# A change to a kernel

A Trainium2 kernel in Tile. Each change is traced through the code before it is run; then its result is given, and at the end why.

## The inputs

The reference program's inputs, by name, type and shape:

~~~text
x: float32 [2, 1024, 256]
cond_2048: float32 [2, 512]
cond_1024: float32 [2, 256]
mask_BxS_ik0: int32 [2, 1024]
mask_BxS_ff1: float32 [2, 1024]
L0_cond_ln_g: float32 [256]
L0_cond_ln_b: float32 [256]
L0_cond_ada_w: float32 [768, 512]
L0_cond_ada_b: float32 [768]
L0_cond_in_proj_w: float32 [1024, 256]
L0_cond_conv_w: float32 [512, 4]
L0_cond_conv_b: float32 [512]
L0_cond_x_proj_w: float32 [96, 512]
L0_cond_dt_proj_w: float32 [512, 64]
L0_cond_dt_proj_b: float32 [512]
L0_cond_A_log: float32 [512, 16]
L0_cond_D_param: float32 [512]
L0_cond_out_proj_w: float32 [256, 512]
L1_cond_norm1_g: float32 [256]
L1_cond_norm1_b: float32 [256]
L1_cond_norm2_g: float32 [256]
L1_cond_norm2_b: float32 [256]
L1_cond_Wx: float32 [512, 256]
L1_cond_bx: float32 [512]
L1_cond_Wz: float32 [512, 256]
L1_cond_bz: float32 [512]
L1_cond_Wf: float32 [256, 512]
L1_cond_bf: float32 [256]
L1_cond_Wada: float32 [768, 512]
L1_cond_bada: float32 [768]
L1_cond_Wc1: float32 [512, 512]
L1_cond_bc1: float32 [512]
L1_cond_Wc2: float32 [512, 512]
L1_cond_bc2: float32 [512]
L1_cond_Wdbc1: float32 [96, 512]
L1_cond_Wdt1: float32 [512, 64]
L1_cond_bdt1: float32 [512]
L1_cond_Alog1: float32 [512, 16]
L1_cond_Dp1: float32 [512]
L1_cond_Wdbc2: float32 [96, 512]
L1_cond_Wdt2: float32 [512, 64]
L1_cond_bdt2: float32 [512]
L1_cond_Alog2: float32 [512, 16]
L1_cond_Dp2: float32 [512]
L2_cond_norm_scale: float32 [256]
L2_cond_norm_bias: float32 [256]
L2_cond_Wq: float32 [256, 256]
L2_cond_bq: float32 [256]
L2_cond_Wk: float32 [256, 256]
L2_cond_bk: float32 [256]
L2_cond_Wv: float32 [256, 256]
L2_cond_bv: float32 [256]
L2_cond_film_emb_W: float32 [512, 512]
L2_cond_film_emb_b: float32 [512]
L2_cond_film_norm_scale: float32 [256]
L2_cond_film_norm_bias: float32 [256]
L2_cond_film_out_W: float32 [256, 256]
L2_cond_film_out_b: float32 [256]
L3_cond_norm_w: float32 [256]
L3_cond_norm_b: float32 [256]
L3_cond_q_w: float32 [256, 256]
L3_cond_q_b: float32 [256]
L3_cond_k_w: float32 [256, 256]
L3_cond_k_b: float32 [256]
L3_cond_v_w: float32 [256, 256]
L3_cond_v_b: float32 [256]
L3_cond_emb_w: float32 [512, 512]
L3_cond_emb_b: float32 [512]
L3_cond_sb_norm_w: float32 [256]
L3_cond_sb_norm_b: float32 [256]
L3_cond_out_w: float32 [256, 256]
L3_cond_out_b: float32 [256]
~~~

## The kernel

This version passes the check below. Parts that the changes do not touch are left out, as marked.

~~~python
from contextlib import ExitStack
import concourse.bass as bass
import concourse.tile as tile
from concourse import mybir
from concourse._compat import with_exitstack
from concourse.bass import ts
from concourse.bass_utils import run_bass_kernel_spmd
from concourse.masks import make_identity
F32 = mybir.dt.float32
I32 = mybir.dt.int32
AF = mybir.ActivationFunctionType
ALU = mybir.AluOpType
AX = mybir.AxisListType
B, T, D, DI, N, R = 2, 1024, 256, 512, 16, 64
H, DH = 16, 16
P = 128
NT = T // P
NS, DS = 4, 32
# ... lines 19 to 25 stand in the diff
for _name, _n in (
    ("ln_g0", 2), ("ln_b0", 2), ("ada_b0", 4), ("conv_w", 16), ("conv_b", 4),
    ("dt_b0", 4), ("D0", 4), ("Alog0", 64),
    ("n2g", 2), ("n2b", 2), ("bx", 4), ("bz", 4), ("bc1", 4), ("bc2", 4),
    ("dt_b1", 4), ("dt_b2", 4), ("D1", 4), ("D2", 4), ("Alog1", 64), ("Alog2", 64),
    ("ng2", 2), ("nb2", 2), ("bk2", 2), ("bv2", 2), ("emb_b2", 4), ("fg2", 2), ("fb2", 2),
    ("ng3", 2), ("nb3", 2), ("bq3", 4), ("bk3", 4), ("emb_b3", 4), ("fg3", 2), ("fb3", 2),
# ... lines 33 to 36 left out
_ROWS = {n: i for i, n in enumerate(("bf1", "bq2", "bo2", "bv3", "bo3"))}
@with_exitstack
def kernel_body(ctx: ExitStack, tc: tile.TileContext, a: dict, out: bass.AP):
    nc = tc.nc
    const = ctx.enter_context(tc.tile_pool(name="const", bufs=1))
    wp = ctx.enter_context(tc.tile_pool(name="wp", bufs=1))
    act = ctx.enter_context(tc.tile_pool(name="act", bufs=15))
    hbp = ctx.enter_context(tc.tile_pool(name="hbp", bufs=8))
    small = ctx.enter_context(tc.tile_pool(name="small", bufs=2))
    dram = ctx.enter_context(tc.tile_pool(name="dram", bufs=1, space=bass.MemoryType.DRAM))
    home = [act]
    def abuf(shape=(P, T), dtype=F32, pool=None):
        return (pool or home[0]).tile(list(shape), dtype, tag="act", name="act_t")
    psum = []
    def wide():
        return psum[-1].tile([P, T], F32, tag="dA", name="dA_t", bufs=2)
    def bank(tag=None):
        tag = tag or mode["bank"]
        return psum[-1].tile([P, 512], F32, tag=tag, name=f"{tag}_t", bufs=banks[tag])
    banks = {"bank": 2, "ys": 2, "av": 1, "sc": 6}
    mode = {"bank": "bank", "part": False, "least": 640}
    def hb():
        return hbp.tile([P, T], F32, tag="hb", name="hb_t")
    def dbuf(shape, name):
        return dram.tile(list(shape), F32, tag=name, name=name)
    work = [0]
    def mm(o, w, x, **kw):
        work[0] += x.shape[-1]
        nc.tensor.matmul(o, w, x, **kw)
# ... lines 66 to 71 stand in the diff
    nc.sync.dma_start(cT, a["condT"])
    mcol_i = const.tile([P, B * NT], I32, tag="mcol_i", name="mcol_i")
    nc.sync.dma_start(mcol_i, a["mask_i_cols"])
    ident = const.tile([P, P], F32, tag="ident", name="ident")
    make_identity(nc, ident)
# ... lines 77 to 84 left out
    blk3 = blk.rearrange("p (j i) -> p j i", i=DH)
    nc.gpsimd.affine_select(
        out=blk3, in_=blk3, compare_op=ALU.is_ge, fill=0.0, base=0,
        pattern=[[-DH, 8], [0, DH]], channel_multiplier=1,
    )
    nc.gpsimd.affine_select(
        out=blk3, in_=blk3, compare_op=ALU.is_ge, fill=0.0, base=DH - 1,
        pattern=[[DH, 8], [0, DH]], channel_multiplier=-1,
    )
    fold = const.tile([P, DS], F32, tag="fold", name="fold")
    nc.vector.tensor_reduce(fold, ident.rearrange("p (c n) -> p c n", n=NS), AX.X, ALU.add)
    keep = const.tile([P, B * NT], F32, tag="keep", name="keep")
    nc.vector.tensor_scalar(keep, mcol_i, 1.0, None, ALU.not_equal)
    def col(name, i=0, n=1):
        at, size = _COLS[name]
        assert i + n <= size
        return cols[:, at + i : at + i + n]
    def row(name):
        t = small.tile([P, D], F32, tag="row", name="row", bufs=1)
        nc.sync.dma_start(t, a["rows"][0, ts(_ROWS[name], D)].partition_broadcast(P))
        return t
    negA = []
    for i in range(3):
        t = const.tile([P, 64], F32, tag=f"negA{i}", name=f"negA{i}")
        nc.scalar.activation(t, col(f"Alog{i}", 0, 64), AF.Exp)
        nc.vector.tensor_scalar_mul(t, t, -1.0)
# ... lines 111 to 116 stand in the diff
        tiles = []
        for k in range(4):
            t = abuf((P, width))
            nc.sync.dma_start(t, a[name][ts(k, P), :width])
            tiles.append(t)
        return tiles
    def cond_cols(w, bias, n, aff):
        o = const.tile([P, n, B], F32, tag=f"cc_{bias}", name=f"cc_{bias}")
        ps = bank()
        for c in range(n):
            for k in range(4):
                mm(
                    ps[:, c * B : (c + 1) * B], w[k][:, ts(c, P)], sc[:, k, :],
# ... lines 130 to 132 left out
        nc.vector.tensor_tensor(
            o, ps[:, : n * B].rearrange("p (c b) -> p c b", b=B),
            col(bias, 0, n).unsqueeze(2).to_broadcast([P, n, B]), ALU.add,
        )
        cond[aff[-1]] = affine(o, *aff)
    def cond_rows(w, scb, brow, at, b, name, res):
        o = const.tile([P, D], F32, tag=name, name=name)
        ps = bank()
# ... lines 141 to 162 left out
    cond = {"gate1": [], "s1": [], "o1": []}
    def cond_first():
        w = load_k("ada_w0", 2 * D)
        for _ in cond_cols(w, "ada_b0", 4, (2, 0, "ln_g0", "ln_b0", "aff0")):
# ... lines 167 to 181 left out
    def cond_later():
# ... lines 183 to 190 left out
        for b in range(B):
# ... lines 192 to 194 left out
            yield from cond_rows(w, scb, brow, 2 * D, b, f"gate1_{b}", cond["gate1"])
            o, s = made
            t = small_t((P, 2, D), "t2", 1)[:, 0, :]
            nc.gpsimd.tensor_scalar(s, s, 1.0, None, ALU.add)
            nc.gpsimd.tensor_tensor(t, s, g1[:, 1, :], ALU.mult)
            nc.gpsimd.tensor_tensor(o, o, t, ALU.add)
            nc.gpsimd.tensor_tensor(s, s, g1[:, 0, :], ALU.mult)
            cond["s1"].append(s)
            cond["o1"].append(o)
            yield
    def cond_last():
        for i in (2, 3):
            w = load_k(f"emb_w{i}", 2 * D)
            yield 4 * T
            yield from cond_cols(
# ... lines 210 to 227 stand in the diff
    def pipe(*pairs):
        last = None
        for make, use in pairs:
            if last is not None:
                last[0](last[1])
                if mode["part"]:
                    yield
            last = (use, make())
            yield
        last[0](last[1])
        yield
    def stats(src, mv):
        for j in range(4):
            st = small_t((P, 6), "st", 4)
            nc.vector.bn_stats(st, src[:, j, :])
            nc.vector.bn_aggr(mv[:, j, :], st)
    def root(mv):
        r = small_t((P, mv.shape[1]), "rstd", 4)
        nc.scalar.activation(r, mv[:, :, 1], AF.Ln, bias=eps)
        nc.scalar.activation(r, r, AF.Exp, scale=-0.5)
# ... lines 248 to 256 left out
    def scaled(src, r, q):
        o = abuf((P, 4, D))
        for j in range(4):
            nc.scalar.activation(
                o[:, j, :], src[:, j, :], AF.Identity,
                bias=q[:, j : j + 1], scale=r[:, j : j + 1],
            )
        return o
    def normed(src, res):
# ... lines 266 to 273 left out
        for i, t in enumerate(src):
            res.append(scaled(t, r[:, ts(i, 4)], q[:, ts(i, 4)]))
            yield
    def silu(t):
        nc.scalar.activation(t, t, AF.Silu)
        nc.scalar.preload_act_table_set("natural_log_exp_and_others")
    def channels(src, dst, func, scale, bias, halves=(0, 1)):
        def turn(i, c):
            ps = bank()
            for j in range(4):
                flip(ps[:, ts(j, P)], src[halves.index(i)][:, j, ts(c, P)])
            return ps
        def take(i, c, ps):
            nc.scalar.activation(
                dst[c][:, ts(i, 512)], ps, AF.Identity, bias=bias(c), scale=scale(c)
            )
        yield from pipe(*(
            (lambda i=i, c=c: turn(i, c), lambda ps, i=i, c=c: take(i, c, ps))
            for i in halves for c in range(2)
        ))
        if func is AF.Silu:
            done = slice(512 * halves[0], 512 * halves[-1] + 512)
# ... lines 296 to 303 stand in the diff
                ps, w[k // 2][:, k % 2, ts(m, P)], src[k][:, ts(ch, 512)],
                start=(k == 0), stop=(k == n - 1),
            )
        return ps
    def projected(w, src, func, bias, res, keep=True, to=None, count=None):
        def take(m, ch, ps):
            if ch == 0:
                res.append(abuf())
            kw = {} if bias is None else {"bias": bias(m)}
            nc.scalar.activation(res[-1][:, ts(ch, 512)], ps, AF.Identity, **kw)
        def leave(m):
# ... lines 315 to 325 stand in the diff
            take(m, 0, ps)
            ps = project(w, src, m, 1)
            yield
            take(m, 1, ps)
            if m < 3:
                ps = project(w, src, m + 1, 0)
            if func is AF.Silu:
# ... lines 333 to 335 left out
    def by_position(w, src, t2, bias=None):
        ps = bank().rearrange("p (t d) -> p t d", t=2)
        n = len(src)
        for i in range(2):
            for k in range(n):
                mm(
                    ps[:, i, :], src[k][:, ts(2 * t2 + i, P)], w[:, k, :],
                    start=(k == 0), stop=(bias is None and k == n - 1),
                )
            if bias is not None:
                mm(ps[:, i, :], ones, bias[0:1, :], start=False, stop=True)
        return ps
    def twice(v, n=2):
        return v.unsqueeze(1).to_broadcast([P, n, D])
    def diag(v, name=None, out=None):
        t = small_t((P, P), name) if out is None else out
        nc.scalar.activation(t, ident, AF.Identity, scale=v)
        return t
    def ssm_inputs(key, u, w_xp, w_dt, dt_b, st):
        dbl = abuf((R + 2 * N, T))
        def low(ch):
            ps = bank()
            for k in range(4):
                mm(
                    ps[: R + 2 * N, :], w_xp[:, k, :], u[k][:, ts(ch, 512)],
                    start=(k == 0), stop=(k == 3),
                )
# ... lines 363 to 373 stand in the diff
            mm(ps, w_dt[:, ts(d, P)], dbl[:R, ts(ch, 512)], start=True, stop=True)
            return ps
        def parts(d, ch, ps, dt, dtu):
            nc.scalar.activation(dt[:, ts(ch, 512)], ps, AF.Abs, bias=col(dt_b, d))
            nc.scalar.activation(dtu[:, ts(ch, 512)], ps, AF.Relu, bias=col(dt_b, d))
        ps = high(0, 0)
        yield
        for d in range(4):
            dt, dtu = abuf(), abuf()
            parts(d, 0, ps, dt, dtu)
            ps = high(d, 1)
            yield
            parts(d, 1, ps, dt, dtu)
            yield
            nc.scalar.activation(dt, dt, AF.Exp, scale=-1.0)
            nc.scalar.activation(dt, dt, AF.Ln, bias=one)
            if d < 3:
# ... lines 391 to 410 stand in the diff
            o, xn, AF.Identity, lambda c: s0[:, c, b : b + 1], lambda c: o0[:, c, b : b + 1]
        )
        w_xp, w_dt = weight("xp_w0", 4, R + 2 * N), weight64("dt_w0")
# ... lines 414 to 420 stand in the diff
            def conv(ch):
                ps = bank()
                for j in range(4):
                    lag = j if ch == 0 else 0
                    mm(
# ... lines 426 to 429 left out
            def shifted(ch, ps):
                nc.scalar.activation(t[:, ts(ch, 512)], ps, AF.Identity, bias=col("conv_b", m))
            yield from pipe(
                (lambda: project(w_in[:1], xn, m, 0), lambda ps: nc.scalar.copy(xin[:, :512], ps)),
                (lambda: project(w_in[:1], xn, m, 1), lambda ps: nc.scalar.copy(xin[:, 512:], ps)),
                (lambda: conv(0), lambda ps: shifted(0, ps)),
# ... lines 436 to 454 stand in the diff
                wz, mz, AF.Identity, lambda m: col(f"bc{i}", m), z, True, st["u"]
# ... lines 456 to 469 stand in the diff
                nc.vector.tensor_tensor(v, v, twice(cond["s1"][b], 4), ALU.mult)
                nc.gpsimd.tensor_tensor(v, v, twice(cond["o1"][b], 4), ALU.add)
                yield
            o = []
            yield from normed(skip, o)
# ... lines 475 to 481 stand in the diff
                o, xn, AF.Identity, lambda c: col("n2g", c), lambda c: col("n2b", c)
            )
            yield from projected(
                w_z, xn, AF.Identity, lambda m: col("bz", m), mz
            )
            wz1 = way(1)
            st2["g"] = dbuf((DI, T), f"g1{b}")
            yield from projected(
                w_x, xn, AF.Silu, lambda m: col("bx", m), [], False, st2["g"], st2["gates"]
            )
            wz2.append(way(2))
            yield from one_way(1, st1, wz1)
        def second():
# ... lines 495 to 519 stand in the diff
            self.soon = []
            self.credit = 0
        def add(self, *steps):
            self.queue.extend(steps)
        def first(self, steps, slots):
            self.soon.append([slots, steps])
        def step(self):
            while self.queue:
                at = work[0]
                try:
                    least = next(self.queue[0])
                    return max(work[0] - at, least or mode["least"])
                except StopIteration:
# ... lines 533 to 538 stand in the diff
                    self.soon.remove(v)
                    self.queue.insert(0, v[1])
            self.credit = min(self.credit + columns, 2 * T)
            while self.queue and self.credit > 0:
# ... lines 543 to 548 stand in the diff
                self.step()
    behind = Behind()
    class Scan:
        def __init__(self, key, nA, Dp, rev, gate, add=None):
            self.st = {"key": key, "have": [], "gates": []}
            self.nA, self.Dp, self.rev, self.gate, self.add = nA, Dp, rev, gate, add
            self.bc = [[None] * NK, [None] * NK]
            self.sp, self.ys, self.rest = {}, {}, {}
        def load_bc(self, k):
            for w in range(2):
                t = bcp.tile([P, T], F32, tag="bc", name="bc")
                at = w * N + k * NS
                nc.sync.dma_start(
                    t,
                    self.st["bc"][at : at + NS, :].unsqueeze(0).to_broadcast([DS, NS, T]),
                )
                self.bc[w][k] = t
        def load_spread(self, c, w):
            behind.until(lambda: len(self.st["have"]) > c // 4)
# ... lines 568 to 583 left out
        def halves(self, dram_t, d, cp):
# ... lines 585 to 592 left out
        def decay(self, c, k):
            dA = wide()
            at = c * NK + k
# ... lines 596 to 601 left out
        def tile(self, c, k, dA, e):
            far = k % 2 == 1 and c % 2 == 0
# ... lines 604 to 612 left out
        def begin(self, d, cp):
# ... lines 614 to 616 left out
            for ch in range(2):
# ... lines 618 to 621 left out
                if self.add is not None:
# ... lines 623 to 625 left out
        def fold(self, d, cp, k, es):
            for ch in range(2):
                for j, e in enumerate(es):
                    at = 64 * ch + DS * j
                    nc.tensor.matmul(
                        self.ys[d, cp][at : at + DS, :], fold, e[:, ts(ch, 512)],
                        start=False, stop=(k == NK - 1),
                    )
        def finish(self, d, cp):
            t = yp.tile([P, 512], F32, tag="y", name="y")
            if self.gate:
                nc.vector.tensor_tensor(t, self.ys[d, cp], self.rest[d]["g"], ALU.mult)
            else:
                nc.scalar.copy(t, self.ys[d, cp])
# ... lines 640 to 647 stand in the diff
        ]
        made = {"decay": {}, "inputs": {}}
        def ahead(n, kind):
            if n < 2 * len(pairs):
                i, d, cp, k = pairs[n // 2]
                made[kind][n] = getattr(scans[i], kind)(4 * d + 2 * cp + n % 2, k)
        def fold(p):
            i, d, cp, k = pairs[p]
            if k == 0:
                scans[i].begin(d, cp)
            scans[i].fold(d, cp, k, [made["inputs"].pop(2 * p + j) for j in range(2)])
        def following(p):
            q = p - pairs[p][3] + NK
            if q < len(pairs):
                i, d, cp, _ = pairs[q]
                return scans[i], 4 * d + 2 * cp
        s = scans[0]
        behind.until(lambda: s.st["have"])
# ... lines 666 to 673 left out
        ahead(0, "decay")
        ahead(0, "inputs")
        ahead(1, "inputs")
        ahead(2, "inputs")
        for p, (i, d, cp, k) in enumerate(pairs):
# ... lines 679 to 684 stand in the diff
            if k == 2 and cp == 1:
                if d < 3:
                    s.load_rest(d + 1)
                elif nxt:
                    nxt[0].load_rest(0)
            ahead(2 * p + 3, "inputs")
            ahead(2 * p + 1, "decay")
            behind.slot(rates[i])
# ... lines 693 to 695 left out
            if ended and not scans[ended[0]].gate:
                scans[ended[0]].finish(*ended[1:])
            s.tile(4 * d + 2 * cp, k, made["decay"].pop(2 * p), made["inputs"][2 * p])
            if ended:
                if scans[ended[0]].gate:
                    scans[ended[0]].finish(*ended[1:])
                if ended[0] < i:
                    after[i - 1]()
            if k == 3:
                s.load_gate(d, cp)
# ... lines 706 to 709 left out
            if k == 1 and nxt:
                nxt[0].load_spread(nxt[1] + 1, 1)
            behind.slot(rates[i])
            s.tile(4 * d + 2 * cp + 1, k, made["decay"].pop(2 * p + 1), made["inputs"][2 * p + 1])
            if final and i + 1 < len(scans):
# ... lines 715 to 723 stand in the diff
        hT = [abuf() for _ in range(2)]
        yield from channels(
# ... lines 726 to 750 stand in the diff
        nc.vector.tensor_scalar(mneg, mneg_i, 1.0, NEG, ALU.is_equal, ALU.mult)
        kp = [abuf((P, 4, D)) for _ in range(2)]
        for c in range(2):
            kT = abuf()
            def masked(ch, ps):
                nc.vector.scalar_tensor_tensor(
                    kT[:, ts(ch, 512)], ps, col("bk2", c), mneg[:, ts(ch, 512)],
                    ALU.add, ALU.add,
                )
            yield from pipe(*(
                (lambda ch=ch: project(w_k, xn, c, ch), lambda ps, ch=ch: masked(ch, ps))
                for ch in range(2)
            ))
            mx = small_t((P, 1), "kmx")
            nc.vector.tensor_reduce(mx, kT, AX.X, ALU.max, negate=True)
            yield
            sm = small_t((P, 1), "ksm")
            nc.scalar.activation(kT, kT, AF.Exp, bias=mx, accum_out=sm)
# ... lines 769 to 792 left out
        yield from pipe(*(
            (lambda t2=t2: by_position(w_vo[:, :, 0:D], xn, t2),
             lambda ps, t2=t2: kept(t2, ps))
# ... lines 796 to 800 left out
        for t2 in range(NT // 2):
# ... lines 802 to 826 left out
        at = small.tile([P, 2, P], F32, tag="at", name="at", bufs=1)
# ... lines 828 to 842 left out
        y = [abuf((P, 4, D)) for _ in range(2)]
        def outer(t2):
            ps = bank()
            for i in range(2):
                for c in range(2):
                    mm(
                        ps[:, ts(2 * i + c, P)], qT[c][:, ts(2 * t2 + i, P)], at[:, c, :],
# ... lines 850 to 852 left out
        def divided(t2, ps):
            nc.vector.tensor_tensor(
                y[t2 // 2][:, ts(t2 % 2, 2), :].rearrange("p t (h e) -> p (t h) e", e=DH),
                ps.rearrange("p (h e) -> p h e", e=DH),
                rq[:, ts(t2, 2), :].rearrange("p t h -> p (t h)").unsqueeze(2)
                .to_broadcast([P, 2 * H, DH]),
                ALU.mult,
            )
        yield from pipe(*(
            (lambda t2=t2: outer(t2), lambda ps, t2=t2: divided(t2, ps))
# ... lines 863 to 869 stand in the diff
        r_bv3 = row("bv3")
        vs = []
        def zeros():
            for _ in range(NT // 2):
                v = abuf((P, 2, H, 32))
# ... lines 875 to 881 stand in the diff
            nc.vector.tensor_tensor(ps, ps, twice(r_bv3), ALU.add)
            for i in range(2):
                nc.scalar.activation(
                    vs[t2][:, i, :, 0:DH], ps[:, i, :].rearrange("p (h e) -> p h e", e=DH),
                    AF.Identity, scale=col("mask3", b * NT + 2 * t2 + i),
                )
            st["v"].append(vs[t2])
        yield from pipe(*(
            (lambda t2=t2: by_position(w_v, xn, t2),
             lambda ps, t2=t2: masked(t2, ps))
            for t2 in range(NT // 2)
        ))
        nc.vector.tensor_scalar(mrow, mrow, 1.0, 1e6, ALU.subtract, ALU.mult)
        for g in range(4):
            qa, ka = [abuf(pool=act if b else None) for _ in range(2)]
            def put(o, ch, bias, ps):
                nc.scalar.activation(o[:, ts(ch, 512)], ps, AF.Identity, bias=bias)
            yield from pipe(
                *((lambda ch=ch: project(w_q, xn, g, ch),
                   lambda ps, ch=ch: put(qa, ch, col("bq3", g), ps)) for ch in range(2)),
# ... lines 902 to 909 stand in the diff
        y = [abuf((P, 4, D))]
        def turn(t):
            ps = bank()
            for g in range(4):
                flip(ps[:, ts(g, P)], st["y"][g][:, ts(t, P)])
            return ps
        def divide(t, ps):
            pv = ps.rearrange("p (h e) -> p h e", e=32)
            rs = small_t((P, H, 1), "rs")
            nc.vector.reciprocal(rs, pv[:, :, DH : DH + 1])
            nc.vector.tensor_tensor(
                y[0][:, t % 4, :].rearrange("p (h e) -> p h e", e=DH),
                pv[:, :, 0:DH], rs.to_broadcast([P, H, DH]), ALU.mult,
            )
        yield from pipe(*(
# ... lines 925 to 927 left out
        yield from stylize(b, y, "aff3", w_o, row("bo3"), src, out[b], (i,))
    def attention(sts, done):
        groups = [(b, g) for b in range(B) for g in range(4)]
        mx, mh = {}, {}
        def qk(n):
# ... lines 933 to 935 left out
        def score(n, step, j, top):
            qa, ka = qk(n)
            r = slice(32 * j, 32 * j + 32)
            at, wide_at = divmod(step, 2) if top else divmod(step, NT)[::-1]
# ... lines 940 to 950 left out
        def maxima(n, half):
# ... lines 952 to 961 left out
            qa = qk(n)[0]
# ... lines 963 to 968 left out
        def sums(part, n, step, es):
# ... lines 970 to 973 left out
            for j in range(4):
                at = (j % 2) * 512 + part * 256
# ... lines 976 to 986 left out
        for n in range(-1, len(groups)):
# ... lines 988 to 990 left out
            for step in range(2 * NT):
# ... lines 992 to 998 left out
                for part in range(2):
# ... lines 1000 to 1018 left out
                    if late is not None:
                        sums(part, *late)
                        if part == 1 and late[0] % 4 == 3 and late[1] == NT - 1:
                            done(late[0] // 4, 0)
                        if part == 1:
                            late = None
                    behind.slot(rate)
                if has_e:
                    late = (n, step, es)
                if step == 2:
                    half1 = None
            if has_m:
                half1 = maxima(n + 1, 1)
            if n in (3, 7):
                for part in range(2):
                    sums(part, *late)
# ... lines 1035 to 1042 stand in the diff
    sts = [{"v": [], "qk": [], "y": []} for _ in range(B)]
    with ExitStack() as s:
        bcp, spread, fin, yp = [
            s.enter_context(tc.tile_pool(name=n, bufs=k))
            for n, k in (("bcp", 8), ("spread", 3), ("fin", 1), ("yp", 2))
        ]
        psum.append(s.enter_context(tc.tile_pool(name="psS", bufs=1, space=bass.MemoryType.PSUM)))
        s00 = Scan("00", negA[0], "D0", False, True)
        s01 = Scan("01", negA[0], "D0", False, True)
        s10 = Scan("10", negA[1], "D1", False, False)
        s20 = Scan("20", negA[2], "D2", True, True, s10)
# ... lines 1054 to 1109 stand in the diff
    f = {k: np.asarray(v) for k, v in i.items()}
    def cols(v):
        return v.reshape(-1, P).T
    def cols2(v):
        return v.reshape(-1, P, v.shape[1]).transpose(1, 0, 2).reshape(P, -1)
    def states(v):
        o = v.reshape(DI // DS, DS, NK, NS).transpose(1, 3, 0, 2)
        return o.reshape(P, -1)
    def heads(v, const_at=None):
        o = np.zeros((*v.shape[:-1], H, 32), v.dtype)
        o[..., :DH] = v.reshape(*v.shape[:-1], H, DH)
        if const_at is not None:
            o[..., const_at] = 1.0
        return o.reshape(*v.shape[:-1], H * 32)
    by_name = {
        "ln_g0": cols(f["L0_cond_ln_g"]), "ln_b0": cols(f["L0_cond_ln_b"]),
        "ada_b0": cols(f["L0_cond_ada_b"][: 2 * D]),
        "conv_w": cols2(f["L0_cond_conv_w"]), "conv_b": cols(f["L0_cond_conv_b"]),
# ... lines 1128 to 1187 left out
~~~

## The check

Each version is built for the chip and then run in the instruction-level simulator with its race detector on. The run must end, and the outputs must be finite and agree with the reference within bounds. A version can fail by a data race, a semaphore race, a deadlock, NaN or inf, wrong values, a read of memory that it has not written, or a refusal by the build. The simulator fills memory that was never written with NaN and refuses most reads of bytes that still belong to an earlier tile. Tile gives a tile its slot at its first write; tiles of one tag take their slots in the order in which the code first writes them, while other ready work may be reordered; a deadlock over slots is found when the kernel is built.

## Change 1, to the kernel above

~~~diff
--- before.py
+++ after.py
@@ -19,7 +19,7 @@
 NK = N // NS
 EPS = 1e-5
 NEG = -1e30
-RATES = (1350, 1550, 1150, 1050, 1150, 1150)
+RATES = (1350, 1500, 1150, 1050, 1250, 1250)
 RATES3 = (640, 400)
 _COLS = {}
 _NCOLS = 0
@@ -66,6 +66,20 @@
     def flip(o, x):
         work[0] += P // 2
         nc.tensor.transpose(o, x, ident)
+    delayed = []
+    def later(slots, what):
+        if mode["part"]:
+            what()
+        else:
+            delayed.append([slots, what])
+    def flush(slots=None):
+        for v in list(delayed):
+            v[0] -= 1
+            if slots is None or v[0] <= 0:
+                delayed.remove(v)
+                v[1]()
+    def save(slots, to, t):
+        later(slots, lambda: nc.sync.dma_start(to, t))
     cols = const.tile([P, _NCOLS], F32, tag="cols", name="cols")
     nc.sync.dma_start(cols, a["cols"])
     cT = const.tile([P, 4, B], F32, tag="cT", name="cT")
@@ -111,6 +125,7 @@
         negA.append(t)
     sc = const.tile([P, 4, B], F32, tag="sc", name="sc")
     nc.scalar.activation(sc, cT, AF.Silu)
+    nc.scalar.preload_act_table_set("natural_log_exp_and_others")
     def small_t(shape, tag, bufs=2):
         return small.tile(list(shape), F32, tag=tag, name=tag, bufs=bufs)
     def load_k(name, width):
@@ -210,18 +225,23 @@
                 w, f"emb_b{i}", 4, (0, 2, f"fg{i}", f"fb{i}", f"aff{i}")
             )
             yield
-    def weight(name, k, width, at=0, k0=0):
+    def weight(name, k, width, at=0, k0=0, slots=0, tag=None):
         t = wp.tile(
-            [P, k, width], F32, tag=f"w{k * width}", name=f"w_{name}",
-            bufs=4 if k * width == 1024 else 1,
+            [P, k, width], F32, tag=tag or f"w{k * width}", name=f"w_{name}",
+            bufs=4 if tag is None and k * width == 1024 else 1,
         )
-        nc.sync.dma_start(
-            t, a[name].rearrange("(k p) m -> p k m", p=P)[:, k0 : k0 + k, at : at + width]
-        )
+        src = a[name].rearrange("(k p) m -> p k m", p=P)[:, k0 : k0 + k, at : at + width]
+        if slots:
+            save(slots, t, src)
+        else:
+            nc.sync.dma_start(t, src)
         return t
-    def weight64(name):
+    def weight64(name, slots=0):
         t = wp.tile([R, DI], F32, tag="dt", name=f"w_{name}")
-        nc.sync.dma_start(t, a[name])
+        if slots:
+            save(slots, t, a[name])
+        else:
+            nc.sync.dma_start(t, a[name])
         return t
     def positions(src, i):
         return src[ts(i, 512), :].rearrange("(t p) d -> p t d", p=P)
@@ -296,8 +316,8 @@
             nc.scalar.activation(dst[0][:, done], dst[0][:, done], func)
             silu(dst[1][:, done])
             yield
-    def project(w, src, m, ch):
-        ps = bank()
+    def project(w, src, m, ch, ps=None):
+        ps = bank() if ps is None else ps
         n = len(src)
         for k in range(n):
             mm(
@@ -315,11 +335,11 @@
             if func is AF.Silu:
                 silu(res[-1])
             if to is not None:
-                nc.sync.dma_start(to[ts(m, P), :], res[-1])
+                save(2, to[ts(m, P), :], res[-1])
             if not keep:
                 res.pop()
             if count is not None:
-                count.append(m)
+                later(2, lambda: count.append(m))
         ps = project(w, src, 0, 0)
         yield
         for m in range(4):
@@ -363,11 +383,22 @@
             return ps
         def take(ch, ps):
             nc.scalar.copy(dbl[:, ts(ch, 512)], ps[: R + 2 * N, :])
-        yield from pipe(*(
-            (lambda ch=ch: low(ch), lambda ps, ch=ch: take(ch, ps)) for ch in range(2)
-        ))
+        if key == "00":
+            pss = [bank() for _ in range(2)]
+            for k in range(4):
+                for ch in range(2):
+                    mm(
+                        pss[ch][: R + 2 * N, :], w_xp[:, k, :], u[k][:, ts(ch, 512)],
+                        start=(k == 0), stop=(k == 3),
+                    )
+            for ch in range(2):
+                take(ch, pss[ch])
+        else:
+            yield from pipe(*(
+                (lambda ch=ch: low(ch), lambda ps, ch=ch: take(ch, ps)) for ch in range(2)
+            ))
         st["bc"] = dbuf((2 * N, T), f"bc_{key}")
-        nc.sync.dma_start(st["bc"], dbl[R : R + 2 * N, :])
+        save(2, st["bc"], dbl[R : R + 2 * N, :])
         st["dt"] = dbuf((2, DI, T), f"dt_{key}")
         def high(d, ch):
             ps = bank()
@@ -391,20 +422,23 @@
                 ps = high(d + 1, 0)
             yield
             nc.gpsimd.tensor_tensor(dt, dt, dtu, ALU.add)
-            nc.sync.dma_start(st["dt"][0, ts(d, P), :], dt)
+            save(3, st["dt"][0, ts(d, P), :], dt)
             if key != "00":
                 yield
             nc.gpsimd.tensor_tensor(dtu, dt, u[d], ALU.mult)
-            nc.sync.dma_start(st["dt"][1, ts(d, P), :], dtu)
-            st["have"].append(d)
+            save(3, st["dt"][1, ts(d, P), :], dtu)
+            later(3, lambda d=d: st["have"].append(d))
     def layer0(b, st):
         xt = [abuf((P, 4, D)) for _ in range(2)]
         for i in range(2):
             nc.sync.dma_start(xt[i], positions(a["x"][b], i))
-        w_in = [weight("in_w", 2, DI, i * DI) for i in range(2)]
+        if b:
+            w_in = [weight("in_w", 2, DI, i * DI) for i in range(2)]
         yield
         o = []
         yield from normed(xt, o)
+        if not b:
+            w_in = [weight("in_w", 2, DI, i * DI) for i in range(2)]
         xn = [abuf() for _ in range(2)]
         s0, o0 = cond["aff0"]
         yield from channels(
@@ -414,7 +448,25 @@
         u = []
         st["u"] = dbuf((DI, T), f"u0{b}")
         st["g"] = dbuf((DI, T), f"g0{b}")
-        for m in range(4):
+        for m in range(4 if b == 0 else 0):
+            ps, t = wide(), abuf()
+            for ch in range(2):
+                project(w_in[:1], xn, m, ch, ps[:, ts(ch, 512)])
+            nc.scalar.activation(
+                t, ps, AF.Identity, bias=col("conv_b", m), scale=col("conv_w", 4 * m + 3)
+            )
+            for j in range(1, 4):
+                nc.vector.scalar_tensor_tensor(
+                    t[:, j:], ps[:, : T - j], col("conv_w", 4 * m + 3 - j), t[:, j:],
+                    ALU.mult, ALU.add,
+                )
+            nc.scalar.activation(t, t, AF.Silu)
+            save(2, st["u"][ts(m, P), :], t)
+            u.append(t)
+            yield
+        if b == 0:
+            nc.scalar.preload_act_table_set("natural_log_exp_and_others")
+        for m in range(4 if b else 0):
             dgs = abuf((P, 4, P))
             dg = [diag(col("conv_w", 4 * m + j), out=dgs[:, j, :]) for j in range(4)]
             xin, t = abuf(), abuf()
@@ -436,19 +488,19 @@
                 (lambda: conv(1), lambda ps: shifted(1, ps)),
             )
             silu(t)
-            nc.sync.dma_start(st["u"][ts(m, P), :], t)
+            save(2, st["u"][ts(m, P), :], t)
             u.append(t)
         yield from ssm_inputs(f"0{b}", u, w_xp, w_dt, "dt_b0", st)
         yield from projected(
             w_in[1:], xn, AF.Silu, None, [], False, st["g"], st["gates"]
         )
-    def layer1(b, x0, st1, st2):
+    def layer1(b, st1, st2):
         mz = []
         xn = []
         def way(i):
             return [weight(f"c{i}_w", 2, DI, 0, k) for k in (0, 2)]
         def one_way(i, st, wz):
-            w_xp, w_dt = weight(f"xp_w{i}", 4, R + 2 * N), weight64(f"dt_w{i}")
+            w_xp, w_dt = weight(f"xp_w{i}", 4, R + 2 * N, slots=2), weight64(f"dt_w{i}", 2)
             st["u"] = dbuf((DI, T), f"u{i}{b}")
             z = []
             yield from projected(
@@ -456,14 +508,9 @@
             )
             yield from ssm_inputs(f"{i}{b}", z, w_xp, w_dt, f"dt_b{i}", st)
         def first():
-            while not written[b]:
-                yield 2 * T
-            xt = [abuf((P, 4, D)) for _ in range(2)]
-            for i in range(2):
-                nc.sync.dma_start(xt[i], positions(x0, i))
+            xt = yield from halves_of(x_of[1][b])
             w_z, w_x = [[weight("xz_w", 2, DI, at)] for at in (DI, 0)]
             st1["x"] = dbuf((T, D), f"x1{b}")
-            yield 4 * T
             skip = []
             yield from normed(xt, skip)
             for v in skip:
@@ -475,7 +522,7 @@
             for i, v in enumerate(skip):
                 nc.gpsimd.tensor_tensor(v, v, twice(cond["gate1"][b], 4), ALU.mult)
                 nc.gpsimd.tensor_tensor(xt[i], xt[i], v, ALU.add)
-                nc.sync.dma_start(positions(st1["x"], i), xt[i])
+                save(3, positions(st1["x"], i), xt[i])
                 yield
             xn.extend(abuf() for _ in range(2))
             yield from channels(
@@ -495,25 +542,25 @@
             yield from one_way(2, st2, wz2[0])
         wz2 = []
         return first(), second()
-    def residual(y, w, bias, src, dst, t2s=range(NT // 2)):
+    def load_src(src, bias, halves=(0, 1)):
         far = bias is not None and mode["part"]
-        def part(v, t2):
-            return v[ts(t2, 2 * P), :].rearrange("(t p) d -> p t d", p=P)
-        def make(t2):
-            xr = small_t((P, 2, D), "xr")
-            nc.sync.dma_start(xr, part(src, t2))
+        xt = [abuf((P, 4, D)) for _ in halves]
+        for i, t in zip(halves, xt):
+            nc.sync.dma_start(t, positions(src, i))
             if far:
-                nc.gpsimd.tensor_tensor(xr, xr, twice(bias), ALU.add)
-            return xr, by_position(w, y, t2, None if far else bias)
-        def use(t2, v):
-            xr, ps = v
+                nc.gpsimd.tensor_tensor(t, t, twice(bias, 4), ALU.add)
+        return xt, None if far else bias
+    def residual(y, w, xt, bias, dst, t2s=range(NT // 2)):
+        def use(t2, ps):
+            xr = xt[(t2 - t2s[0]) // 2][:, ts(t2 % 2, 2), :]
             nc.vector.tensor_tensor(xr, xr, ps, ALU.add)
-            nc.sync.dma_start(part(dst, t2), xr)
+            save(2, dst[ts(t2, 2 * P), :].rearrange("(t p) d -> p t d", p=P), xr)
         return pipe(*(
-            (lambda t2=t2: make(t2), lambda v, t2=t2: use(t2, v)) for t2 in t2s
+            (lambda t2=t2: by_position(w, y, t2, bias), lambda ps, t2=t2: use(t2, ps))
+            for t2 in t2s
         ))
     x0 = [dbuf((T, D), f"x0{b}") for b in range(B)]
-    written, ready = [False] * B, [False] * B
+    x_of = {n: [[] for _ in range(B)] for n in (1, 2, 3)}
     class Behind:
         def __init__(self):
             self.queue = []
@@ -533,6 +580,7 @@
                     self.queue.pop(0)
             return 0
         def slot(self, columns):
+            flush(1)
             for v in list(self.soon):
                 v[0] -= 1
                 if v[0] <= 0:
@@ -543,6 +591,9 @@
                 self.credit -= self.step()
         def until(self, done):
             while not done():
+                if delayed:
+                    flush()
+                    continue
                 while self.soon:
                     self.queue.insert(0, self.soon.pop(0)[1])
                 assert self.queue
@@ -640,8 +691,8 @@
             if "y" not in self.st:
                 self.st["y"] = dbuf((DI, T), f"y_{self.st['key']}")
             for ch, dst in enumerate(self.halves(self.st["y"], d, cp)):
-                nc.sync.dma_start(dst, t[ts(ch, 64), :])
-    def chain(scans, rates, after):
+                save(1, dst, t[ts(ch, 64), :])
+    def chain(scans, rates, early, after):
         pairs = [
             (i, d, cp, k)
             for i in range(len(scans)) for d in range(4) for cp in range(2) for k in range(NK)
@@ -679,6 +730,8 @@
             s = scans[i]
             nxt = following(p)
             final = d == 3 and cp == 1
+            if d == 3 and cp == 0 and k == 0:
+                early[i]()
             if k == 0 and nxt:
                 for w in range(2):
                     nxt[0].load_spread(nxt[1], w)
@@ -715,9 +768,10 @@
                 scans[i + 1].load_bc(k)
         fold(len(pairs) - 1)
         scans[-1].finish(3, 1)
-        after[-1]()
+        flush()
     def stylize(b, y, aff, w_o, bias, src, dst, halves=(0, 1)):
         s, o = cond[aff]
+        xt, bias = load_src(src, bias, halves)
         yn = []
         yield from normed(y, yn)
         y.clear()
@@ -726,25 +780,31 @@
             yn, hT, AF.Silu, lambda c: s[:, c, b : b + 1], lambda c: o[:, c, b : b + 1], halves
         )
         yield from residual(
-            hT, w_o, bias, src, dst, range(2 * halves[0], 2 * halves[-1] + 2)
+            hT, w_o, xt, bias, dst, range(2 * halves[0], 2 * halves[-1] + 2)
         )
-    def normed_channels(src, g, bias, xn, then=lambda: None):
-        xb = [abuf((P, 4, D)) for _ in range(2)]
-        for i in range(2):
-            nc.sync.dma_start(xb[i], positions(src, i))
-        yield 4 * T
+    def hand_over(src, there):
+        def load():
+            xt = [abuf((P, 4, D)) for _ in range(2)]
+            for i in range(2):
+                nc.sync.dma_start(xt[i], positions(src, i))
+            there.extend(xt)
+        later(4, load)
+    def halves_of(there):
+        while not there:
+            yield 2 * T
+        return list(there)
+    def normed_channels(there, g, bias, xn, then=lambda: None):
+        xb = yield from halves_of(there)
         o = []
         yield from normed(xb, o)
         then()
         xn.extend(abuf() for _ in range(2))
         yield from channels(o, xn, AF.Identity, lambda c: col(g, c), lambda c: col(bias, c))
     def layer2(b, src, dst):
-        while not ready[b]:
-            yield 2 * T
         w_qk, w_vo = [weight("w2", 2, 2 * D, 2 * i * D) for i in range(2)]
         w_k = [w_qk[:, :, D:]]
         xn = []
-        yield from normed_channels(src, "ng2", "nb2", xn)
+        yield from normed_channels(x_of[2][b], "ng2", "nb2", xn)
         mneg_i, mneg = abuf((P, T), I32), abuf()
         nc.sync.dma_start(mneg_i, a["mask_i"][b].partition_broadcast(P))
         yield 2 * T
@@ -863,7 +923,8 @@
             for t2 in range(NT // 2)
         ))
         yield from stylize(b, y, "aff2", w_vo[:, :, D:], row("bo2"), src, dst)
-    def layer3(b, src, st):
+        hand_over(dst, x_of[3][b])
+    def layer3(b, st):
         xn = []
         w_q, w_k = [[weight("qk_w3", 2, DI, at)] for at in (0, DI)]
         w_v = weight("vo_w3", 2, D)
@@ -875,7 +936,7 @@
                 nc.gpsimd.memset(v, 0.0)
                 nc.gpsimd.memset(v[:, :, :, DH : DH + 1], 1.0)
                 vs.append(v)
-        yield from normed_channels(src, "ng3", "nb3", xn, zeros)
+        yield from normed_channels(x_of[3][b], "ng3", "nb3", xn, zeros)
         mrow = abuf((4, T))
         nc.sync.dma_start(mrow, a["mask_f"][b].partition_broadcast(4))
         def masked(t2, ps):
@@ -902,8 +963,8 @@
                 *((lambda ch=ch: project(w_k, xn, g, ch),
                    lambda ps, ch=ch: put(ka, ch, col("bk3", g), ps)) for ch in range(2)),
             )
-            nc.sync.dma_start(ka[DH + 1 :: 32, :], mrow)
-            st["qk"].append((qa, ka))
+            save(2, ka[DH + 1 :: 32, :], mrow)
+            later(2, lambda v=(qa, ka): st["qk"].append(v))
             yield
     def last(b, st, src, i):
         w_o = weight("vo_w3", 2, D, D)
@@ -1035,8 +1096,8 @@
                 late = None
                 done(n // 4, 1)
         mode.update(bank="sc", part=False)
-        while behind.queue:
-            behind.step()
+        while behind.queue or behind.soon:
+            behind.slot(2 * T)
     x2 = [dbuf((T, D), f"x2{b}") for b in range(B)]
     x3 = [dbuf((T, D), f"x3{b}") for b in range(B)]
     ctx.enter_context(tc.manual_schedule())
@@ -1054,56 +1115,64 @@
         s11 = Scan("11", negA[1], "D1", False, False)
         s21 = Scan("21", negA[2], "D2", True, True, s11)
         p00, p01 = layer0(0, s00.st), layer0(1, s01.st)
-        p10, p20 = layer1(0, x0[0], s10.st, s20.st)
-        p11, p21 = layer1(1, x0[1], s11.st, s21.st)
-        def gathered(st, w, gate):
-            y = [abuf() for _ in range(4)]
-            for d in range(4):
-                nc.sync.dma_start(y[d], st["y"][ts(d, P), :])
-            nc.gpsimd.tensor_tensor(w, w, twice(gate, 4), ALU.mult)
-            return y
-        def out0(b, st):
-            w = weight("out_w0", 4, D)
-            y = gathered(st, w, cond["gate0"][b])
-            def steps():
-                yield from residual(y, w, None, a["x"][b], x0[b])
-                written[b] = True
-            return steps()
-        def out1(b, st, x1):
-            w, bias = weight("f_w", 4, D), row("bf1")
-            y = gathered(st, w, cond["gate1"][b])
-            nc.gpsimd.tensor_tensor(bias, bias, cond["gate1"][b], ALU.mult)
-            def steps():
-                yield from residual(y, w, bias, x1, x2[b])
-                ready[b] = True
-            return steps()
+        p10, p20 = layer1(0, s10.st, s20.st)
+        p11, p21 = layer1(1, s11.st, s21.st)
+        class Closing:
+            def __init__(self, name, gate, b, st, src, dst, n, bias=None):
+                self.name, self.gate, self.b, self.st = name, gate, b, st
+                self.src, self.dst, self.n, self.bias = src, dst, n, bias
+            def early(self):
+                gate = cond[self.gate][self.b]
+                self.w = weight(self.name, 4, D, tag="wout")
+                self.row = self.bias and row(self.bias)
+                nc.gpsimd.tensor_tensor(self.w, self.w, twice(gate, 4), ALU.mult)
+                if self.bias:
+                    nc.gpsimd.tensor_tensor(self.row, self.row, gate, ALU.mult)
+            def after(self):
+                y = [abuf() for _ in range(4)]
+                res = []
+                def load():
+                    res.extend(load_src(self.src(), self.row))
+                    for d in range(4):
+                        nc.sync.dma_start(y[d], self.st["y"][ts(d, P), :])
+                def steps():
+                    while not res:
+                        yield 2 * T
+                    yield from residual(y, self.w, *res, self.dst)
+                    hand_over(self.dst, x_of[self.n][self.b])
+                later(3, load)
+                behind.first(steps(), 6)
+        outs = [
+            Closing("out_w0", "gate0", b, s0.st, lambda b=b: a["x"][b], x0[b], 1)
+            for b, s0 in enumerate((s00, s01))
+        ] + [
+            Closing("f_w", "gate1", b, s2.st, lambda s1=s1: s1.st["x"], x2[b], 2, "bf1")
+            for b, (s1, s2) in enumerate(((s10, s20), (s11, s21)))
+        ]
         behind.add(p00)
         for _ in range(7):
             behind.step()
         behind.add(
             cond_first(), p01, cond_later(), p10, p20, cond_last(), p11, p21,
-            layer2(0, x2[0], x3[0]), layer3(0, x3[0], sts[0]),
+            layer2(0, x2[0], x3[0]), layer3(0, sts[0]),
         )
         chain(
             [s00, s01, s10, s20, s11, s21],
             RATES,
-            [
-                lambda: behind.first(out0(0, s00.st), 3),
-                lambda: behind.first(out0(1, s01.st), 3),
-                lambda: None,
-                lambda: behind.first(out1(0, s20.st, s10.st["x"]), 3),
-                lambda: None,
-                lambda: None,
-            ],
+            *zip(*(
+                (o.early, o.after) if o else (lambda: None, lambda: None)
+                for o in (outs[0], outs[1], None, outs[2], None, outs[3])
+            )),
         )
         behind.until(lambda: len(sts[0]["qk"]) == 4)
     home[0] = ctx.enter_context(tc.tile_pool(name="act2", bufs=17))
     psum.append(ctx.enter_context(tc.tile_pool(name="psA", bufs=1, space=bass.MemoryType.PSUM)))
     banks["bank"] = 1
     mode.update(part=True, least=320)
+    outs[3].after()
     def done(b, half):
         behind.add(last(b, sts[b], x3[b], half))
-    behind.add(out1(1, s21.st, s11.st["x"]), layer2(1, x2[1], x3[1]), layer3(1, x3[1], sts[1]))
+    behind.add(layer2(1, x2[1], x3[1]), layer3(1, sts[1]))
     attention(sts, done)
 def _layout(i):
     import numpy as np
~~~

### Trace

1. Inventory, in diff order.
   - `RATES`: scan 1 goes from 1550 to 1500, scans 4 and 5 from 1150 to 1250.
   - New `delayed`, `later`, `flush`, `save`: DMAs and list appends are emitted some slots later, except when `mode["part"]` is set.
   - A table preload after the `sc` Silu.
   - `weight`/`weight64`: optional delayed load and a `tag`.
   - `project`: optional `ps`.
   - `projected`, `ssm_inputs`: delayed stores, delayed `count` and `have`; key "00" holds two `bank` tiles.
   - `layer0`: `w_in` load moved; for b=0 the convolution runs in a `dA` tile on ScalarE and VectorE.
   - `layer1`: x arrives through `x_of`; its `xp_w` and `dt_w` loads and its `x1` store are delayed.
   - `load_src`/`residual`: x comes from `act` tiles instead of tag `xr`.
   - `slot`, `until`, `chain`: flushing and the `early` hook.
   - `hand_over`/`halves_of` replace `written`/`ready`.
   - `layer2`, `layer3`: x through `x_of`; the `mrow` copy and the `qk` append are delayed.
   - `Closing` replaces `out0`/`out1`; tag `wout` is new; the final drain loop also covers `soon`.

2. Lambda captures. `save(slots, to, t)` binds its own arguments. `leave(m)` is a function, so `count.append(m)` keeps its m. `have` uses `d=d`, `qk` uses `v=(qa, ka)`. Nothing binds late.

3. Can a DRAM buffer be read before its delayed store is emitted? `st["bc"]` is saved with 2 slots. `have.append(0)` comes later in the list with 3. `flush(1)` takes one from every entry and keeps list order, so bc is emitted first. Both `dt` rows are saved with 3, before `have` with 3. The first scan starts with `behind.until(lambda: s.st["have"])`. The next scan's `load_bc` is issued in the final pair, after `load_spread(nxt[1], w)` has waited on `have`. `g` is saved with 2 before `count` with 2. Closed by list order.

4. y and x hand-over. `finish` saves with 1, then `after` enqueues `load` with 3. On the gated path `finish` precedes `after[i - 1]()` in the code. Residual stores have 2 and `hand_over` has 4, enqueued afterwards. After the last scan `flush()` empties the list, then `outs[3].after()` runs with part=True, so `load` executes at once. `x1` is saved with 3 and read after two whole scans. Closed.

5. Is a tile changed between the delayed save and its emission? `dt` is only read by `tensor_tensor(dtu, dt, u[d])`. `u`, `z`, and `xt[i]` after the gate add are only read in the printed code. The slices `xr` are disjoint per t2: (t2-0)//2 and t2%2 give 0/0, 0/1, 1/0, 1/1. With halves (1,), t2s is 2,3 and the index is 0. `y` tiles come from a pool of 2, one per eight slots, with delay 1. Closed.

6. Delayed weights. In `one_way` the loads of `xp_w` and `dt_w` have 2 slots. `projected` runs first with four source tiles: 4·512 = 2048 columns per `project`, eight of them, against about 1000 to 1500 columns per slot. The load is emitted after two flushes, or at once by `until`, which flushes before each step. The first read in `ssm_inputs` comes later. Closed.

7. Can the waiting generators spin for ever? `while not res: yield 2 * T` needs `load`. In `until`, `if delayed: flush()` runs it before any step. In `slot`, a cost of 2048 drives the credit down and later slots flush. p10 waits for `x_of[1][0]`, filled after scan 0; scan 2 needs p10, and a whole scan of 64 slots lies between. p11 waits for `x_of[1][1]`, filled after scan 1, and scan 4 needs it, so two whole scans lie between. The attention tail loops on `behind.queue or behind.soon`. Closed.

8. Convolution for b=0. `wide()` is [128,1024] fp32, two banks; `project` writes `ps[:, ts(ch, 512)]`, one bank per matmul, `start` at k=0. `dA` 2·2, `bank` 2 and `ys` 2 make 8 banks. The activation gives w[3]·x + b; j=1..3 add w[3-j]·x[t-j] to `t[:, j:]`, a causal four-tap filter. The VectorE instruction has one PSUM tensor input, as the Trainium skill (PSUM page) requires. The convolution runs inside `behind.until(lambda: s.st["have"])`, before the first `ahead(0, "decay")`, so no open scan tile blocks it. Legal and right in value.

9. Key "00": two `bank` tiles from two buffers, each its own bank. Interleaved groups in different banks do not clear each other's bits; the Trainium skill (PSUM page) bounds the zero region to one bank. `high` takes a bank after both copies. Closed.

10. Space. `wout` adds 4·256·4 = 4096 bytes. The removed `xr` freed 2 · (2·256·4) = 4096 bytes. Net zero.

11. Single-buffer `wout`. Its load comes at d=3, cp=0, k=0. The previous closing starts 6 slots after its `after`, which is called at k=2 of the next scan's first group, and takes four `by_position` calls of 2048 columns, under ten slots. The next load is at slot 48. Closed. `gate0` must exist by slot 48 of scan 0; about 65000 columns pass, against about 17000 of rest for p00 plus `cond_first`. Its filling lines are left out.

12. Single-buffer `row`. `early` for `outs[3]` writes `row("bf1")` in scan 5, slot 48, and the row is last read only after the chain. Does `row("bv3")` of `layer3(0)` overlap? If `bv3` were still to be read, or not yet written, slot waits would cycle through the sync queue. After `masked`, the four g rounds cost about 4·1024 + 2·640 each, 21500 in all; 16 slots at 1250 give 20000. Work after scan 3 comes to roughly: closing 10000, rest of p21 20000, `layer2(0)` 65000, `layer3(0)` 45000, so 140000 of 160000. `masked` then ends near 120000, before slot 48 of scan 5 at 140000. The raised rates widen that margin. Probably closed, but left-out yields enter the sum.

13. `act`, 15 buffers. A closing now takes 4 y plus 2 x tiles. In a `projected` of way 2: mz 4 + z up to 4 + 6 = 14. In `ssm_inputs` mz is dead: z 4, dbl 1, dt/dtu about two pairs because of the 3-slot delay (4), plus 6 = 15. Three live pairs would make 17, and a slot wait on a later save would be a deadlock. Is the phase hit? After scan 0 the queue is past p01 (about 85000 of 86400, and the load is 3 slots on), so `cond_later` with seven tiles runs. After scan 1 it is about 10000 columns into p20, in `projected`. After scan 3 it is about 16000 into p21, at the end of `projected` or start of `ssm_inputs`, where few pairs live. x handed over early adds 2 while p20 or p21 finishes: 4+1+6+2 = 13. It fits by estimate, tightly.

14. Part mode. `outs[3].after()` has `far` true: the bias is added to both x tiles on GpSimd immediately, so the bf1 row is released before `bo2` or `bv3` of b=1. `last` likewise consumes `bo3` in `load_src`. The six tiles come from `act2` with 17. Closed.

15. Weighing. No order, value or legality fault appears. The riskiest new accesses are the delayed saves, closed by list order in `flush` and by `until` flushing first. What remains is a slot deadlock from step 12 or 13, which depends on totals that the estimates put on the safe side. A pass is the forecast, with deadlock as the main alternative.

Verdict before the run: it passes the check (chance of passing: 66 in 100).

### Result

The version produced NaN or inf.

~~~text
output 0 (2, 1024, 256): relative error nan (under 2e-2 is asked for); farthest at (1, 512, 0): nan for 0.8331349492073059; 131072 of 524288 elements are not finite
~~~

## Trying a fix

The message names 131072 elements, which is 512·256, with the farthest at (1, 512, 0): the size of the half written by `last(1, sts[1], x3[1], 1)`, the last generator queued. The tail sets `part=False`, so `save(2, ...)` in `residual` only appends to `delayed`. `slot` calls `flush(1)` before it steps. The step with `use(2)` costs 1024 columns; the one with `use(3)` costs 320, then the queue empties. At most one more `slot` follows `use(2)`, so its count reaches 1, never 0, and the save of `use(3)` is not counted at all. The tail looks at `queue` and `soon`, not `delayed`, so neither DMA is emitted. Emptying `delayed` there repairs this; `chain` already ends with `flush()`, and `until` flushes before testing again.

~~~diff
--- before.py
+++ after.py
@@ -1099,4 +1099,5 @@
         while behind.queue or behind.soon:
             behind.slot(2 * T)
+        flush()
     x2 = [dbuf((T, D), f"x2{b}") for b in range(B)]
     x3 = [dbuf((T, D), f"x3{b}") for b in range(B)]
~~~

The `flush()` after the tail loop emits the two remaining output stores, covering rows 512 to 1023 of batch 1, while the `act2` tiles are still available. No tile or buffer is added, and no later work can reuse those slots, so space and slot order stay as they were. The remaining risk is a wrong finite value elsewhere that the NaN hid; the earlier run already passed the build and reached the comparison. Chance of passing: 93 in 100.

The patched version passed the check.

The run confirms that the missing flush was the whole failure; the patched version was not run on a chip. The patch cures it: it adds two stores and gives up none of the delays. No other exit needs mending in the printed lines. One number is wrong: for "costs 1024 columns" the true count is 1536, since `far` is false and `bo3` adds 2·256. Nor do the printed lines show that the save of `use(3)` "is not counted at all": if its step uses up the credit, one more `slot` is needed to find the generator at its end, and that brings this count to 1 as well. Neither count reaches 0, so the conclusion holds.

## Why change 1 failed

The deciding rule comes from the code: a DMA held in `delayed` does not exist until `flush` calls it, and one that is never emitted writes nothing. A chip would leave those rows unwritten too. Before the change `residual` called `nc.sync.dma_start` directly, so the end of the drain loop could not strand a store.

The trace in hindsight. Step 7 stopped short, though its answer that no generator spins for ever held. It quoted the loop on `behind.queue or behind.soon` and closed it for termination alone, without asking whether `delayed` was empty at the exit. Step 4 checked the `flush()` that ends `chain`, but no step looked for its counterpart at the end of `attention`. The printed `mode.update(bank="sc", part=False)`, directly above that loop, shows that `later` delays again for the last generator.

Step 14 also put `last` wholly in part mode. For batch 1, half 1 the generator first runs after the reset, so `bo3` enters through the `ones` matmul and is not consumed in `load_src`. Step 11's 2048 columns per call likewise miss the bias matmul in the closing of `outs[2]`, where `bf1` adds 512; the next `wout` load is still far off. Step 15 inherited the omission of step 7, and its "No order, value or legality fault appears" is false: order inside `flush` says nothing about entries that `flush` never reaches.

The deadlock left open in steps 12 and 13 did not occur: the failing version was built and ran to an output. The patched version keeps those tags and buffer counts, and it passed.

To carry over. When a change turns immediate stores into queued callbacks, check at every exit of the emitting code that the callback queue is drained or that a later flush is sure to drain it, and follow the mode flag that chooses queueing through each reset up to the last store.
